# A change to a kernel

A Trainium2 kernel in Tile for eight cores. Each change is traced through the code before it is run; then its result is given, and at the end why.

## The inputs

From the reference program:

~~~python
kernel_name = 'mk_flamingo_gated_d1_seqx_r4_d9c9ec'
~~~

The reference program's inputs, by name, type and shape, before any split over the cores:

~~~text
x: bfloat16 [4, 512, 512]
ctx_1024: bfloat16 [4, 512, 256]
g_xattn: bfloat16 [1]
g_ffn: bfloat16 [1]
L0_xattn_Wq: bfloat16 [128, 256]
L0_xattn_bq: bfloat16 [128]
L0_xattn_Wk: bfloat16 [128, 256]
L0_xattn_bk: bfloat16 [128]
L0_ffn_Wr: bfloat16 [64, 512]
L0_ffn_router_bias: bfloat16 [64]
L0_ffn_affinity: bfloat16 [64, 4]
L0_ffn_te_W1: bfloat16 [256, 512]
L0_ffn_te_b1: bfloat16 [256]
L0_ffn_te_W2: bfloat16 [4, 256]
L0_ffn_te_b2: bfloat16 [4]
L0_ffn_Wg: bfloat16 [64, 512, 128]
L0_ffn_Wu: bfloat16 [64, 512, 128]
L0_ffn_Wd: bfloat16 [64, 128, 512]
L0_ffn_Sg: bfloat16 [2, 512, 512]
L0_ffn_Su: bfloat16 [2, 512, 512]
L0_ffn_Sd: bfloat16 [2, 512, 512]
~~~

## The kernel

This version passes the check below. Lines that stand in the diff are not repeated here, as marked.

~~~python
import numpy as np
import concourse.bass as bass
from concourse import mybir
from concourse.libnrt import (
    PhysicalAddress,
    get_dma_mask_from_physical,
    logical_to_physical_core_id,
)
from concourse.kernels.custom_comms.operand import DstId, remote_transfer
from concourse.masks import make_identity
dt = mybir.dt
BF, FH, F32 = dt.bfloat16, dt.float16, dt.float32
ACT = mybir.ActivationFunctionType
ALU = mybir.AluOpType
AX = mybir.AxisListType
ENG = mybir.EngineType
NT = 4
P = 128
EL = 32
CAP = 24
NG = 8
GE = 4
NX = 4
XPOS = 6
LV = -(-P // CAP) - 1
EDGES = (0, 256, 384, 512)
NQ = len(EDGES) - 1
def input_shard_spec():
    b = ("core_a", "core_b")
    return {
        "x": (b, None, None),
        "ctx_1024": (b, None, None),
        "L0_ffn_Wg": ("hbm", None, None),
        "L0_ffn_Wu": ("hbm", None, None),
        "L0_ffn_Wd": ("hbm", None, None),
        "L0_ffn_Sg": ("hbm", None, None),
        "L0_ffn_Su": ("hbm", None, None),
        "L0_ffn_Sd": ("hbm", None, None),
    }
def kernel(tc, ins, outs):
    nc = tc.nc
    with (
        tc.sbuf_pool(name="keep", bufs=1) as keep,
        tc.psum_pool(name="ps", bufs=1) as ps,
        tc.manual_schedule(engines={ENG.PE, ENG.DVE, ENG.Activation}),
    ):
        body(tc, nc, ins, outs[0], keep, ps)
def body(tc, nc, ins, out, keep, ps):
    I = {k.replace("L0_xattn_", "").replace("L0_ffn_", ""): v for k, v in ins.items()}
    sync, act, pool, dve, pe = nc.sync, nc.scalar, nc.gpsimd, nc.vector, nc.tensor
    mid_cm = tc.sbuf_pool(name="mid", bufs=1)
    mid = mid_cm.__enter__()
    attn_cm = tc.sbuf_pool(name="attn", bufs=1)
    ap = attn_cm.__enter__()
    def PT(shape, dtype, tag):
        return ps.tile(shape, dtype, name=tag, tag=tag, bufs=4 if tag == "acc" else 2)
    def pbc(a, n=P):
        return a.partition_broadcast(n)
    def row(a):
        return a.rearrange("(o n) -> o n", o=1)
    idb = keep.tile([P, P], BF, name="idb")
# ... lines 62 to 79 stand in the diff
    w1_sb = ap.tile([P, 2, 512], BF, name="w1_sb")
    w2_sb = ap.tile([4, 256], BF, name="w2_sb")
    b1_sb = ap.tile([1, 256], BF, name="b1_sb")
    b2_sb = ap.tile([1, 4], BF, name="b2_sb")
    g2 = keep.tile([P, 2], BF, name="g2")
    sync.dma_start(out=g2[:, 0:1], in_=pbc(I["g_xattn"][:]))
    sync.dma_start(out=g2[:, 1:2], in_=pbc(I["g_ffn"][:]))
    sync.dma_start(out=w1_sb[:], in_=I["te_W1"][:, :].rearrange("(c p) d -> p c d", p=P))
    sync.dma_start(out=w2_sb[:], in_=I["te_W2"][:, :])
    sync.dma_start(out=b1_sb[:], in_=row(I["te_b1"][:]))
    sync.dma_start(out=b2_sb[:], in_=row(I["te_b2"][:]))
    mhalf = keep.tile([P, NT], F32, name="mhalf")
    pool.memset(mhalf[:], -0.5)
    h = (pool.partition_id()) % 2
    wr_sb = ap.tile([64, 512], BF, name="wr_sb")
    rb_sb = ap.tile([P, 64], BF, name="rb_sb")
    af_sb = ap.tile([P, 64, 4], BF, name="af_sb")
    for i, off in ((0, h * 32), (1, 32 - h * 32)):
        pool.dma_start(out=wr_sb[i * 32:(i + 1) * 32, :], in_=I["Wr"][bass.ds(off, 32), :])
        pool.dma_start(out=rb_sb[:, i * 32:(i + 1) * 32], in_=pbc(I["router_bias"][bass.ds(off, 32)]))
        pool.dma_start(out=af_sb[:, i * 32:(i + 1) * 32, :], in_=pbc(I["affinity"][bass.ds(off, 32), :]))
    sg_sb = keep.tile([P, 4, 512], BF, name="sg_sb")
    su_sb = keep.tile([P, 4, 512], BF, name="su_sb")
    sd_sb = keep.tile([P, 4, 512], BF, name="sd_sb", tag="sd")
    sync.dma_start(out=sg_sb[:], in_=I["Sg"][0, :, :].rearrange("(p k) f -> p k f", k=4))
    sync.dma_start(out=su_sb[:], in_=I["Su"][0, :, :].rearrange("(p k) f -> p k f", k=4))
    wg_all = keep.tile([P, EL, 4, 128], BF, name="wg_all")
    wu_all = keep.tile([P, EL, 4, 128], BF, name="wu_all")
    wd_all = keep.tile([P, EL, 512], BF, name="wd_all")
    for g in range(NG):
        es = slice(g * GE, (g + 1) * GE)
        sync.dma_start(out=wg_all[:, es], in_=I["Wg"][es, :, :].rearrange("e (p k) f -> p e k f", k=4))
        sync.dma_start(out=wu_all[:, es], in_=I["Wu"][es, :, :].rearrange("e (p k) f -> p e k f", k=4))
        sync.dma_start(out=wd_all[:, es], in_=I["Wd"][es, :, :].rearrange("e f d -> f e d"))
        if g == 0:
            sync.dma_start(out=sd_sb[:], in_=I["Sd"][0, :, :].rearrange("(j p) d -> p j d", p=P))
    ups = keep.tile([P, P], FH, name="ups")
    pool.memset(ups[:], 1.0)
    pool.affine_select(out=ups[:], in_=ups[:], compare_op=ALU.is_gt, fill=0.0, base=0,
                       pattern=[[1, P]], channel_multiplier=-1)
    one1 = keep.tile([P, P], FH, name="one1")
    pool.memset(one1[:], 1.0)
    avg = keep.tile([P, 1], FH, name="avg")
    pool.memset(avg[:], 1.0 / 512)
    ctab = np.zeros((P, 32 + 32 + LV + NX + 40), np.float32)
    ctab[:, :32] = np.where(np.arange(32) < CAP, np.arange(1, 33), -1.0)
    ctab[:, 32:64] = np.arange(32)
    ctab[:, 64:64 + LV] = CAP * np.arange(1, LV + 1)
    ctab[:, 64 + LV:64 + LV + NX] = np.arange(1, NX + 1)
    ctab[:, 64 + LV + NX:] = NX * np.arange(40)
    iota_t = nc.inline_tensor(ctab)
    consts = keep.tile([P, ctab.shape[1]], F32, name="consts")
    pool.dma_start(out=consts[:], in_=iota_t[:, :])
    iota = consts[:, 0:32]
    eidx = consts[:, 32:64]
    lvls = consts[:, 64:64 + LV]
    xidx = consts[:, 64 + LV:64 + LV + NX]
    rnds = consts[:, 64 + LV + NX:]
    flat = keep.tile([P, NT, 512], FH, name="flat")
    flatT = keep.tile([P, 4, 512], FH, name="flatT", tag="fT")
    x1h = keep.tile([P, NT, 512], FH, name="x1h")
    tg = keep.tile([P, 2], F32, name="tg")
    wsel = keep.tile([P, NT, EL], F32, name="wsel")
    pos1 = keep.tile([P, NT, EL], F32, name="pos1")
    cumf = keep.tile([P, LV, EL], F32, name="cumf")
    rbase = keep.tile([P, 1], F32, name="rbase")
    nr_i = keep.tile([1, 1], dt.int32, name="nr_i")
    hsh = keep.tile([P, 4, 512], BF, name="hsh", tag="hsh")
    ctxT = ap.tile([P, 2, 512], BF, name="ctxT")
    wqT = ap.tile([P, 2, P], BF, name="wqT")
    wkT = ap.tile([P, 2, P], BF, name="wkT")
    qT = ap.tile([P, 512], F32, name="qT")
    kT = ap.tile([P, 512], F32, name="kT")
    bqkf = ap.tile([P, 2], F32, name="bqkf")
    pw = PT([P, 4, P], BF, "w")
    for c in range(2):
        pe.transpose(pw[:, c, :], wq_sb[:, c * P:(c + 1) * P], idb[:])
    for c in range(2):
        pe.transpose(pw[:, 2 + c, :], wk_sb[:, c * P:(c + 1) * P], idb[:])
    pcs = []
    for c in range(2):
        pc = PT([P, 4, P], BF, "gu")
        for t in range(NT):
            pe.transpose(pc[:, t, :], ctx_sb[:, t, c * P:(c + 1) * P], idb[:])
        pcs.append(pc)
    act.copy(out=wqT[:], in_=pw[:, 0:2, :])
    dve.tensor_copy(out=wkT[:], in_=pw[:, 2:4, :])
    act.copy(out=ctxT[:, 0, :], in_=pcs[0][:].rearrange("p t f -> p (t f)"))
    dve.tensor_copy(out=ctxT[:, 1, :], in_=pcs[1][:].rearrange("p t f -> p (t f)"))
    dve.tensor_copy(out=bqkf[:], in_=bqk[:])
    pq = PT([P, 512], F32, "w")
    pk = PT([P, 512], F32, "gu")
    for c in range(2):
        pe.matmul(pq[:], lhsT=wqT[:, c, :], rhs=ctxT[:, c, :], start=c == 0, stop=c == 1)
    for c in range(2):
        pe.matmul(pk[:], lhsT=wkT[:, c, :], rhs=ctxT[:, c, :], start=c == 0, stop=c == 1)
    act.activation(out=qT[:], in_=pq[:], func=ACT.Identity, bias=bqkf[:, 0:1])
    dve.tensor_scalar(out=kT[:], in0=pk[:], scalar1=bqkf[:, 1:2], scalar2=None, op0=ALU.add)
    act.activation(out=tg[:], in_=g2[:], func=ACT.Tanh)
    en = []
    for m in range(NT):
        p_ = PT([P, 512], F32, "acc")
        pe.matmul(p_[:], lhsT=qT[:, m * P:(m + 1) * P], rhs=kT[:], start=True, stop=True)
        en.append(p_)
    xln = ap.tile([P, NT, 512], FH, name="xln")
    mv = ap.tile([P, NT, 2], F32, name="mv")
    def ln1_stats(t):
        st = ap.tile([P, 6], F32, name=f"st{t}")
        dve.bn_stats(out=st[:], in_=x_sb[:, t, :])
        dve.bn_aggr(out=mv[:, t, :], in_=st[:])
    rs1_ = ap.tile([P, NT], F32, name="rs1_")
    ve1 = ap.tile([P, NT], F32, name="ve1")
    def ln1_rstd(a, b):
        pool.tensor_scalar(out=ve1[:, a:b], in0=mv[:, a:b, 1], scalar1=1e-5, scalar2=None, op0=ALU.add)
        pool.tensor_tensor(out=rs1_[:, a:b], in0=ve1[:, a:b], in1=mhalf[:, a:b], op=ALU.pow)
    def ln1_apply(t):
        dve.tensor_scalar(out=xln[:, t, :], in0=x_sb[:, t, :], scalar1=mv[:, t, 0:1], scalar2=rs1_[:, t:t + 1],
                          op0=ALU.subtract, op1=ALU.mult)
    attT = ap.tile([P, 4, 512], FH, name="attT")
    xlnT = ap.tile([P, 4, 512], FH, name="xlnT")
    nm = ap.tile([P, NT], F32, name="nm")
    zs = ap.tile([P, NT], F32, name="zs")
    rz = ap.tile([P, NT], F32, name="rz")
    prs, p16s = [], []
    def soft_max(m):
        dve.tensor_reduce(out=nm[:, m:m + 1], in_=en[m][:], axis=AX.X, op=ALU.max, negate=True)
        pr = ap.tile([P, 512], F32, name="pr", tag="pr", bufs=2)
        act.activation(out=pr[:], in_=en[m][:], func=ACT.Exp, bias=nm[:, m:m + 1], accum_out=zs[:, m:m + 1])
        prs.append(pr)
    def soft_scale(m):
        dve.reciprocal(out=rz[:, m:m + 1], in_=zs[:, m:m + 1])
        p16 = ap.tile([P, 512], FH, name="p16", tag="p16", bufs=2)
        dve.tensor_scalar(out=p16[:], in0=prs[m][:], scalar1=rz[:, m:m + 1], scalar2=None, op0=ALU.mult)
        px = PT([P, 4, P], FH, "w")
        for n in range(4):
            pe.transpose(px[:, n, :], p16[:, n * P:(n + 1) * P], idh[:])
        (act.copy if m != 2 else dve.tensor_copy)(out=attT[:, :, m * P:(m + 1) * P], in_=px[:])
    wrT = ap.tile([P, 4, 64], BF, name="wrT")
    w2T = ap.tile([P, 2, 4], BF, name="w2T")
    w1T = ap.tile([P, 4, 2, P], BF, name="w1T")
    def tr_w1(c):
        pw = PT([P, 4, P], BF, "w")
        for k in range(4):
            pe.transpose(pw[:, k, :], w1_sb[:, c, k::4], idb[:])
        act.copy(out=w1T[:, :, c, :], in_=pw[:])
    def tr_wr():
        pw = PT([P, 4, 64], BF, "gu")
        for k in range(4):
            pe.transpose(pw[:, k, :], wr_sb[:, k::4], idb[:64, :64])
        act.copy(out=wrT[:], in_=pw[:])
        pw = PT([P, 2, 4], BF, "gu")
# ... lines 231 to 279 stand in the diff
    def x1_norm(t):
        dve.tensor_scalar(out=flat[:, t, :], in0=x1[:, t, :], scalar1=sx[:, t, 1:2], scalar2=sx[:, t, 3:4],
                          op0=ALU.add, op1=ALU.mult)
        for k in range(4):
            pe.matmul(pmean[:, k:k + 1], lhsT=flat[:, t, k::4], rhs=avg[:], start=t == 0 and k == 0,
                      stop=t == NT - 1 and k == 3, skip_group_check=True)
        px = PT([P, 4, P], FH, "w")
        for k in range(4):
            pe.transpose(px[:, k, :], flat[:, t, k::4], idh[:])
        return px
    def x1_tr(t, px):
        (act.copy if t < 3 else dve.tensor_copy)(out=flatT[:, :, t * P:(t + 1) * P], in_=px[:])
    dve.memset(pmean[:], 0.0)
    x1_sum(0)
# ... lines 294 to 301 stand in the diff
    x1_tr(2, px2)
    px3 = x1_norm(3)
    meanT = ap.tile([P, 4], FH, name="meanT")
    dve.tensor_copy(out=meanT[:], in_=pmean[:])
    ph1 = PT([P, 2], F32, "gu")
    for c in range(2):
        for k in range(4):
            pe.matmul(ph1[:, c:c + 1], lhsT=w1T[:, k, c, :], rhs=meanT[:, k:k + 1], start=k == 0, stop=False)
        pe.matmul(ph1[:, c:c + 1], lhsT=b1_sb[0:1, c * P:(c + 1) * P], rhs=one1[0:1, 0:1], start=False, stop=True)
    h1 = ap.tile([P, 2], FH, name="h1")
    act.activation(out=h1[:], in_=ph1[:], func=ACT.Gelu)
    x1_tr(3, px3)
    afh = ap.tile([P, 64, 4], F32, name="afh")
    pool.tensor_scalar(out=afh[:], in0=af_sb[:], scalar1=0.5, scalar2=None, op0=ALU.mult)
    plg = PT([P, NT, 64], F32, "acc")
    for t in range(NT):
        for k in range(4):
            pe.matmul(plg[:, t, :], lhsT=flatT[:, k, t * P:(t + 1) * P], rhs=wrT[:, k, :], start=k == 0, stop=k == 3)
    ptl = PT([P, 4], F32, "gu")
    for c in range(2):
        pe.matmul(ptl[:], lhsT=h1[:, c:c + 1].to_broadcast([P, P]), rhs=w2T[:, c, :], start=c == 0, stop=False)
    pe.matmul(ptl[:], lhsT=one1[0:1, :], rhs=b2_sb[0:1, :], start=False, stop=True)
    sh_ps = {}
    def shared_mm(j, which, tag):
        w_ = (sg_sb, su_sb)[which]
        p_ = PT([P, 512], F32, tag)
        for k in range(4):
            pe.matmul(p_[:], lhsT=w_[:, k, j * P:(j + 1) * P], rhs=flatT[:, k, :], start=k == 0, stop=k == 3)
        sh_ps[j, which] = p_
    def shared_act(j):
        sl = mid.tile([P, 512], F32, name="sls", tag="sls", bufs=1)
        act.activation(out=sl[:], in_=sh_ps[j, 0][:], func=ACT.Silu)
        dve.scalar_tensor_tensor(out=hsh[:, j, :], in0=sl[:], scalar=tg[:, 1:2], in1=sh_ps[j, 1][:],
                                 op0=ALU.mult, op1=ALU.mult)
    shared_mm(0, 0, "acc")
    shared_mm(0, 1, "acc")
    shared_mm(1, 0, "acc")
    tnm = ap.tile([P, 1], F32, name="tnm")
    dve.tensor_reduce(out=tnm[:], in_=ptl[:], axis=AX.X, op=ALU.max, negate=True)
    te = ap.tile([P, 4], F32, name="te")
    tz = ap.tile([P, 1], F32, name="tz")
# ... lines 343 to 359 stand in the diff
    mloc = mid.tile([P, NT, EL], FH, name="mloc")
# ... lines 361 to 403 stand in the diff
        fl = mid.tile([P, LV, EL], F32, name="fl")
        dve.tensor_tensor(out=fl[:], in0=ce[:].unsqueeze(1).broadcast_to([P, LV, EL]),
                          in1=lvls.unsqueeze(2).broadcast_to([P, LV, EL]), op=ALU.is_gt)
        cu = mid.tile([P, LV, EL], F32, name="cu")
        f2 = fl[:].rearrange("p j e -> p (j e)")
        dve.tensor_tensor_scan(out=cu[:].rearrange("p j e -> p (j e)"), data0=f2, data1=f2, initial=0.0,
                               op0=ALU.add, op1=ALU.max)
        pool.tensor_tensor(out=cumf[:], in0=cu[:], in1=fl[:], op=ALU.mult)
        nrf = mid.tile([P, 40], F32, name="nrf")
        dve.tensor_scalar(out=nrf[:], in0=rnds, scalar1=cu[:, LV - 1, EL - 1:EL], scalar2=None, op0=ALU.is_lt)
        nrs = mid.tile([1, 1], F32, name="nrs")
        dve.tensor_reduce(out=nrs[:], in_=nrf[0:1, :], axis=AX.X, op=ALU.add)
        dve.tensor_copy(out=nr_i[:], in_=nrs[:])
        pool.memset(rbase[:], 0.0)
    attn_cm.__exit__(None, None, None)
    with tc.sbuf_pool(name="moe", bufs=1) as mp:
        rx = [mp.tile([P, 7, NT, EDGES[q + 1] - EDGES[q]], BF, name=f"rx{q}") for q in range(NQ)]
        packs = {}
        def packed(kind, n):
            shape, dtype = ([GE, NT, 32], BF) if kind == "hb" else ([GE, P], FH)
            if n != "f" and n >= 5:
                if kind not in packs:
                    tag = "hsh" if kind == "hb" else "sd"
                    packs[kind] = keep.tile([P, 4] + shape, dtype, name=f"{kind}p", tag=tag)
                    if kind == "hb":
                        pool.memset(packs[kind][:], 0.0)
                return packs[kind][:, n - 5]
            t_ = (mid if n != "f" and n < 2 else mp).tile([P] + shape, dtype, name=f"{kind}{n}")
            if kind == "hb":
                pool.memset(t_[:], 0.0)
            return t_[:]
        def shared_down(t):
            pe.matmul(acc[t][:], lhsT=idh[:], rhs=x1h[:, t, :], start=True, stop=False, skip_group_check=True)
            for j in range(4):
# ... lines 438 to 449 stand in the diff
                for t in range(NT):
                    pe.matmul(px[:, :, t, :], lhsT=flat[:, t, k::4], rhs=self.sel[:, :, t, :CAP],
                              start=True, stop=True)
                (act.copy if k % 2 else dve.tensor_copy)(
                    out=self.XT[:, k].rearrange("p e t s -> p (e t s)"), in_=px[:].rearrange("p e t s -> p (e t s)"))
# ... lines 455 to 467 stand in the diff
                act.activation(out=sl[:], in_=self.pgu[:, 0], func=ACT.Silu)
# ... lines 469 to 484 stand in the diff
                pool.tensor_tensor(
                    out=selw[:], in0=self.sel[:],
                    in1=self.wts.rearrange("p t e -> p e t").unsqueeze(3).broadcast_to([P, GE, NT, 32]),
                    op=ALU.mult)
                pst = PT([P, GE, P], FH, "w")
# ... lines 490 to 507 stand in the diff
            oh = mp.tile([P, NX, LV, EL], FH, name="oh")
            dve.tensor_tensor(out=oh[:], in0=cr[:].unsqueeze(1).broadcast_to([P, NX, LV, EL]),
                              in1=xidx.unsqueeze(2).unsqueeze(3).broadcast_to([P, NX, LV, EL]), op=ALU.is_equal)
            ohe = mp.tile([P, NX, EL], F32, name="ohe")
            dve.tensor_reduce(out=ohe[:], in_=oh[:].rearrange("p x j e -> p x e j"), axis=AX.X, op=ALU.add)
            pool.tensor_tensor(out=oh[:], in0=oh[:],
                               in1=lvls.unsqueeze(1).unsqueeze(3).broadcast_to([P, NX, LV, EL]), op=ALU.mult)
            bx = mp.tile([P, NX], F32, name="bx")
            tmp = mp.tile([P, NX, EL], F32, name="tmpe")
            pool.tensor_tensor(out=tmp[:], in0=ohe[:], in1=eidx.unsqueeze(1).broadcast_to([P, NX, EL]), op=ALU.mult)
            big = mp.tile([P, NT, NX, EL], FH, name="big")
            bigw = mp.tile([P, NT, NX, EL], FH, name="bigw")
            for t in range(NT):
                pool.tensor_tensor(out=big[:, t], in0=ohe[:], in1=pos1[:, t].unsqueeze(1).broadcast_to([P, NX, EL]), op=ALU.mult)
# ... lines 522 to 528 stand in the diff
            exf = mp.tile([1, NX], F32, name="exf")
            dve.tensor_reduce(out=exf[:], in_=tmp[0:1], axis=AX.X, op=ALU.add)
            dve.tensor_copy(out=ex[:], in_=exf[:])
            px_ = mp.tile([P, NT, NX], F32, name="posx")
            wx_ = mp.tile([P, NT, NX], F32, name="wx")
# ... lines 534 to 539 stand in the diff
                return (wg_all[:, d].rearrange("p o k f -> p (o k) f"), wu_all[:, d].rearrange("p o k f -> p (o k) f"),
                        wd_all[:, d, :].rearrange("p o d -> p (o d)"))
# ... lines 542 to 620 stand in the diff
                first = arm.logical - rank
                def phys(lg_):
                    return logical_to_physical_core_id(lg_ % 128, arm.node_id_4, trn_type="TRN2")
                root = phys(first)
                pa = PhysicalAddress.from_phys(root)
                if rank:
                    cc.remote_dma_fused([remote_transfer(
                        dst_ids=[DstId(rid=pa.rid, pnc=pa.pnc)],
                        dma_engine_mask=get_dma_mask_from_physical(arm.pa.phys, root),
                        remote_sem=cc.sems[q].sem,
                        src=pb[q].rearrange("p t d -> p (t d)"),
                        dst=rx[q][:, rank - 1].rearrange("p t d -> p (t d)"))])
                else:
# ... lines 634 to 674 stand in the diff
~~~

## The check

Each version is built for the chip and then run in the instruction-level simulator with its race detector on. The run must end, and the outputs must be finite and agree with the reference within bounds. A version can fail by a data race, a semaphore race, a deadlock, NaN or inf, wrong values, a read of memory that it has not written, or a refusal by the build. The simulator fills memory that was never written with NaN and refuses most reads of bytes that still belong to an earlier tile. Tile gives a tile its slot at its first write; tiles of one tag take their slots in the order in which the code first writes them, while other ready work may be reordered; a deadlock over slots is found when the kernel is built.

## Change 1, to the kernel above

~~~diff
--- before.py
+++ after.py
@@ -62,18 +62,26 @@
     make_identity(nc, idb[:])
     idh = keep.tile([P, P], FH, name="idh")
     make_identity(nc, idh[:])
-    warm = keep.tile([P, 1], F32, name="warm")
-    dve.memset(warm[:], 0.0)
-    act.activation(out=warm[:], in_=warm[:], func=ACT.Exp)
     ctx_sb = ap.tile([P, NT, 256], BF, name="ctx_sb")
     wq_sb = ap.tile([P, 256], BF, name="wq_sb")
     wk_sb = ap.tile([P, 256], BF, name="wk_sb")
     x_sb = ap.tile([P, NT, 512], BF, name="x_sb")
-    sync.dma_start(out=wq_sb[:], in_=I["Wq"][:, :])
-    sync.dma_start(out=ctx_sb[:], in_=I["ctx_1024"][0, :, :].rearrange("(t p) c -> p t c", p=P))
+    act.dma_start(out=wq_sb[:], in_=I["Wq"][:, :])
     act.dma_start(out=wk_sb[:], in_=I["Wk"][:, :])
     for t in range(0, NT, 2):
+        sync.dma_start(out=ctx_sb[:, t:t + 2], in_=I["ctx_1024"][0, t * P:t * P + 256, :].rearrange("(t p) c -> p t c", p=P))
+    for t in range(0, NT, 2):
         sync.dma_start(out=x_sb[:, t:t + 2], in_=I["x"][0, t * P:t * P + 256, :].rearrange("(t p) c -> p t c", p=P))
+    warm = keep.tile([P, 1], F32, name="warm")
+    dve.memset(warm[:], 0.0)
+    act.activation(out=warm[:], in_=warm[:], func=ACT.Exp)
+    zero = ap.tile([P, 512], BF, name="zero")
+    dve.memset(zero[:], 0.0)
+    def keep_warm(n, tag="acc"):
+        pz = PT([P, 512], F32, tag)
+        for _ in range(n):
+            pe.matmul(pz[:], lhsT=zero[:, :P], rhs=zero[:], start=True, stop=True)
+    keep_warm(5)
     bqk = ap.tile([P, 2], BF, name="bqk")
     act.dma_start(out=bqk[:, 0:1], in_=I["bq"][:].rearrange("(p o) -> p o", o=1))
     act.dma_start(out=bqk[:, 1:2], in_=I["bk"][:].rearrange("(p o) -> p o", o=1))
@@ -231,49 +239,53 @@
         for c in range(2):
             pe.transpose(pw[:, c, :], w2_sb[:, c * P:(c + 1) * P], idb[:4, :4])
         act.copy(out=w2T[:], in_=pw[:])
-    ln1_stats(0)
-    ln1_stats(1)
-    ln1_rstd(0, 2)
-    ln1_stats(2)
-    soft_max(0)
-    ln1_stats(3)
-    ln1_rstd(2, 4)
-    soft_max(1)
-    tr_w1(0)
-    ln1_apply(0)
-    ln1_apply(1)
-    soft_scale(0)
-    soft_max(2)
-    tr_w1(1)
-    ln1_apply(2)
-    ln1_apply(3)
-    soft_scale(1)
-    soft_max(3)
-    tr_wr()
-    act.activation(out=warm[:], in_=warm[:], func=ACT.Gelu)
-    for k in range(4):
+    def xln_tr(k, eng):
         px = PT([P, 4, P], FH, "gu")
         for t in range(NT):
             pe.transpose(px[:, t, :], xln[:, t, k * P:(k + 1) * P], idh[:])
-        (act.copy if k % 2 else dve.tensor_copy)(out=xlnT[:, k, :], in_=px[:].rearrange("p t f -> p (t f)"))
-        if k == 1:
-            soft_scale(2)
+        eng(out=xlnT[:, k, :], in_=px[:].rearrange("p t f -> p (t f)"))
+    ln1_stats(0)
+    tr_w1(0)
+    ln1_stats(1)
+    ln1_rstd(0, 2)
+    soft_max(0)
+    tr_w1(1)
+    ln1_stats(2)
+    soft_max(1)
+    tr_wr()
+    soft_scale(0)
+    ln1_stats(3)
+    ln1_rstd(2, 4)
+    soft_max(2)
+    soft_scale(1)
+    ln1_apply(0)
+    ln1_apply(1)
+    soft_max(3)
+    ln1_apply(2)
+    ln1_apply(3)
+    xln_tr(0, dve.tensor_copy)
+    xln_tr(1, act.copy)
+    soft_scale(2)
+    xln_tr(2, dve.tensor_copy)
+    xln_tr(3, act.copy)
+    xm = [PT([P, 512], F32, "acc") for _ in range(NT)]
+    for t in range(NT):
+        for n in range(4):
+            pe.matmul(xm[t][:, :256], lhsT=xlnT[:, n, t * P:(t + 1) * P], rhs=attT[:, n, :256], start=n == 0, stop=n == 3)
     soft_scale(3)
+    act.activation(out=warm[:], in_=warm[:], func=ACT.Gelu)
     x1 = ap.tile([P, NT, 512], F32, name="x1")
     sx = ap.tile([P, NT, 4], F32, name="sx")
     pmean = PT([P, 4], F32, "gu")
-    xm = []
     for t in range(NT):
-        pm = PT([P, 512], F32, "acc")
         for n in range(4):
-            pe.matmul(pm[:], lhsT=xlnT[:, n, t * P:(t + 1) * P], rhs=attT[:, n, :], start=n == 0, stop=n == 3)
-        xm.append(pm)
+            pe.matmul(xm[t][:, 256:], lhsT=xlnT[:, n, t * P:(t + 1) * P], rhs=attT[:, n, 256:], start=n == 0, stop=n == 3)
     def x1_sum(t):
         pm = xm[t]
         dve.scalar_tensor_tensor(out=x1[:, t, :], in0=pm[:], scalar=tg[:, 0:1], in1=x_sb[:, t, :],
                                  op0=ALU.mult, op1=ALU.add, accum_out=sx[:, t, 0:1])
         dve.tensor_scalar(out=sx[:, t, 1:2], in0=sx[:, t, 0:1], scalar1=-1.0 / 512, scalar2=None, op0=ALU.mult)
-        sq = ap.tile([P, 512], F32, name="sq", tag="sq", bufs=2)
+        sq = ap.tile([P, 512], F32, name="sq", tag="sq", bufs=1)
         act.activation(out=sq[:], in_=x1[:, t, :], func=ACT.Square, bias=sx[:, t, 1:2], accum_out=sx[:, t, 2:3])
         pool.tensor_scalar(out=sx[:, t, 2:3], in0=sx[:, t, 2:3], scalar1=1.0 / 512, scalar2=1e-5, op0=ALU.mult, op1=ALU.add)
         pool.tensor_tensor(out=sx[:, t, 3:4], in0=sx[:, t, 2:3], in1=mhalf[:, 0:1], op=ALU.pow)
@@ -294,8 +306,8 @@
     x1_sum(1)
     x1_sum(2)
     px0 = x1_norm(0)
+    x1_sum(3)
     x1_tr(0, px0)
-    x1_sum(3)
     px1 = x1_norm(1)
     x1_tr(1, px1)
     px2 = x1_norm(2)
@@ -343,17 +355,20 @@
     act.activation(out=te[:], in_=ptl[:], func=ACT.Exp, bias=tnm[:], accum_out=tz[:])
     for t in range(NT):
         act.mul(out=x1h[:, t, :], in_=x1[:, t, :], mul=0.5)
+    rbf = mid.tile([P, 64], F32, name="rbf")
+    pool.tensor_copy(out=rbf[:], in_=rb_sb[:])
     dom = mid.tile([P, 64], F32, name="dom")
-    dve.tensor_scalar(out=dom[:], in0=afh[:, :, 0], scalar1=te[:, 0:1], scalar2=None, op0=ALU.mult)
-    for q in range(1, 4):
-        dve.scalar_tensor_tensor(out=dom[:], in0=afh[:, :, q], scalar=te[:, q:q + 1], in1=dom[:],
-                                 op0=ALU.mult, op1=ALU.add)
+    domt = mid.tile([P, 64, 4], F32, name="domt")
+    dve.tensor_tensor(out=domt[:], in0=afh[:], in1=te[:].unsqueeze(1).broadcast_to([P, 64, 4]), op=ALU.mult)
     trz = mid.tile([P, 1], F32, name="trz")
     dve.reciprocal(out=trz[:], in_=tz[:])
+    dve.tensor_reduce(out=dom[:], in_=domt[:], axis=AX.X, op=ALU.add)
     domb = ap.tile([P, 64], F32, name="domb")
     dve.scalar_tensor_tensor(out=domb[:], in0=dom[:], scalar=trz[:], in1=rb_sb[:], op0=ALU.mult, op1=ALU.add)
     se = mid.tile([P, NT, 64], F32, name="se")
     dve.tensor_tensor(out=se[:], in0=plg[:], in1=domb[:].unsqueeze(1).broadcast_to([P, NT, 64]), op=ALU.add)
+    lg = mid.tile([P, NT, 64], F32, name="lg")
+    pool.tensor_tensor(out=lg[:], in0=se[:], in1=rbf[:].unsqueeze(1).broadcast_to([P, NT, 64]), op=ALU.subtract)
     t8 = mid.tile([P, NT, 8], F32, name="t8")
     for t in range(NT):
         dve.max(out=t8[:, t, :], in_=se[:, t, :])
@@ -361,43 +376,39 @@
     dve.tensor_tensor(out=mloc[:], in0=se[:, :, :EL], in1=t8[:, :, 3:4].broadcast_to([P, NT, EL]), op=ALU.is_ge)
     ppos = PT([P, NT, EL], F32, "gu")
     pe.matmul(ppos[:], lhsT=ups[:], rhs=mloc[:], start=True, stop=True)
+    lmx = mid.tile([P, NT], F32, name="lmx")
+    dve.tensor_reduce(out=lmx[:], in_=lg[:], axis=AX.X, op=ALU.max, negate=True)
+    mk = mid.tile([P, NT, 64], FH, name="mk")
+    dve.tensor_tensor(out=mk[:], in0=se[:], in1=t8[:, :, 3:4].broadcast_to([P, NT, 64]), op=ALU.is_ge)
     dve.scalar_tensor_tensor(out=pos1[:], in0=ppos[:], scalar=1.0, in1=mloc[:], op0=ALU.add, op1=ALU.mult)
-    def make_sel(pos, pool_):
-        s = pool_.tile([P, GE, NT, 32], FH, name="sel", tag="sel", bufs=2)
-        dve.tensor_tensor(
+    def make_sel(pos, eng):
+        s = keep.tile([P, GE, NT, 32], FH, name="sel", tag="sel", bufs=3)
+        eng.tensor_tensor(
             out=s[:],
             in0=pos.rearrange("p t e -> p e t").unsqueeze(3).broadcast_to([P, GE, NT, 32]),
             in1=iota.unsqueeze(1).unsqueeze(1).broadcast_to([P, GE, NT, 32]),
             op=ALU.is_equal)
         return s
-    sel0 = make_sel(pos1[:, :, 0:GE], keep)
+    sel0 = make_sel(pos1[:, :, 0:GE], dve)
     pcnt = PT([P, NT, EL], F32, "gu")
     pe.matmul(pcnt[:], lhsT=one1[:], rhs=mloc[:], start=True, stop=True)
-    lg = mid.tile([P, NT, 64], F32, name="lg")
-    lmx = mid.tile([P, NT], F32, name="lmx")
     ee = mid.tile([P, NT, 64], F32, name="ee")
     s2 = mid.tile([P, NT], F32, name="s2")
-    mk = mid.tile([P, NT, 64], FH, name="mk")
     em = mid.tile([P, NT, 64], F32, name="em")
     s1 = mid.tile([P, NT], F32, name="s1")
     rs1 = mid.tile([P, NT], F32, name="rs1")
     ce = mid.tile([P, EL], F32, name="ce")
     def w_logits():
-        dve.tensor_scalar(out=dom[:], in0=dom[:], scalar1=trz[:], scalar2=None, op0=ALU.mult)
-        dve.tensor_tensor(out=lg[:], in0=plg[:], in1=dom[:].unsqueeze(1).broadcast_to([P, NT, 64]), op=ALU.add)
-        dve.tensor_reduce(out=lmx[:], in_=lg[:], axis=AX.X, op=ALU.max, negate=True)
         for t in range(NT):
             act.activation(out=ee[:, t, :], in_=lg[:, t, :], func=ACT.Exp, bias=lmx[:, t:t + 1],
                            accum_out=s2[:, t:t + 1])
-        act.activation(out=warm[:], in_=warm[:], func=ACT.Silu)
+        pool.tensor_tensor(out=em[:], in0=ee[:], in1=mk[:], op=ALU.mult)
     def w_weights():
-        dve.tensor_tensor(out=mk[:], in0=se[:], in1=t8[:, :, 3:4].broadcast_to([P, NT, 64]), op=ALU.is_ge)
-        dve.tensor_tensor(out=em[:], in0=ee[:], in1=mk[:], op=ALU.mult)
         dve.tensor_reduce(out=s1[:], in_=em[:], axis=AX.X, op=ALU.add)
         dve.scalar_tensor_tensor(out=s1[:], in0=s2[:], scalar=1e-8, in1=s1[:], op0=ALU.mult, op1=ALU.add)
         dve.reciprocal(out=rs1[:], in_=s1[:])
         dve.tensor_scalar(out=rs1[:], in0=rs1[:], scalar1=tg[:, 1:2], scalar2=None, op0=ALU.mult)
-        dve.tensor_tensor(out=wsel[:], in0=em[:, :, :EL], in1=rs1[:].unsqueeze(2).broadcast_to([P, NT, EL]), op=ALU.mult)
+        pool.tensor_tensor(out=wsel[:], in0=em[:, :, :EL], in1=rs1[:].unsqueeze(2).broadcast_to([P, NT, EL]), op=ALU.mult)
     def x_count():
         dve.tensor_reduce(out=ce[:], in_=pcnt[:].rearrange("p t e -> p e t"), axis=AX.X, op=ALU.max)
     def x_list():
@@ -438,12 +449,12 @@
                 pe.matmul(acc[t][:], lhsT=hsh[:, j, t * P:(t + 1) * P], rhs=sd_sb[:, j, :],
                           start=False, stop=False, skip_group_check=True)
         class Group:
-            def __init__(self, n, pos, wts, weights, sel=None):
+            def __init__(self, n, pos, wts, weights, sel=None, eng=None):
                 self.hb = packed("hb", n)
                 self.ST = packed("ST", n)
                 self.weights = weights
                 self.wts = wts
-                self.sel = sel if sel is not None else make_sel(pos, keep)
+                self.sel = sel if sel is not None else make_sel(pos, eng or dve)
                 self.XT = mid.tile([P, 4, GE, NT, CAP], FH, name="XT", tag="XT", bufs=2)
             def gather(self, k):
                 px = PT([P, GE, NT, CAP], F32, "w")
@@ -455,13 +466,12 @@
             def gu_start(self, gi):
                 self.gi = gi
                 self.pgu = PT([P, 2, 2, NT * CAP], F32, "gu")
-            def gu_mm(self, i):
+            def gu_mm(self, i, q):
                 e = self.gi * 2 + i
-                wg, wu, _ = self.weights(e)
-                for q, w_ in ((0, wg), (1, wu)):
-                    for k in range(4):
-                        pe.matmul(self.pgu[:, q, i], lhsT=w_[:, k, :],
-                                  rhs=self.XT[:, k, e].rearrange("p t s -> p (t s)"), start=k == 0, stop=k == 3)
+                w_ = self.weights(e)[q]
+                for k in range(4):
+                    pe.matmul(self.pgu[:, q, i], lhsT=w_[:, k, :],
+                              rhs=self.XT[:, k, e].rearrange("p t s -> p (t s)"), start=k == 0, stop=k == 3)
             def gu_act(self):
                 gi = self.gi
                 sl = mid.tile([P, 2, NT * CAP], F32, name="sl", tag="sl", bufs=2)
@@ -469,16 +479,15 @@
                 dve.tensor_tensor(out=self.hb[:, 2 * gi:2 * gi + 2, :, :CAP],
                                   in0=sl[:].rearrange("p e (t s) -> p e t s", t=NT),
                                   in1=self.pgu[:, 1].rearrange("p e (t s) -> p e t s", t=NT), op=ALU.mult)
-            def y_start(self, q):
-                self.q, self.w = q, EDGES[q + 1] - EDGES[q]
-                self.Y = mp.tile([P, GE, self.w], BF, name="Y", tag="Y", bufs=4, padded_shape=[P, GE, 256])
+            def y_start(self, lo, hi):
+                self.lo, self.hi, self.w = lo, hi, hi - lo
+                self.Y = mp.tile([P, GE, self.w], BF, name="Y", tag="Y", bufs=6)
             def y(self, e0, tag="w", eng=0):
                 n = 512 // self.w
-                lo, hi = EDGES[self.q], EDGES[self.q + 1]
                 py = PT([P, n, self.w], F32, tag)
                 for i in range(n):
                     pe.matmul(py[:, i], lhsT=self.hb[:, e0 + i].rearrange("p t s -> p (t s)"),
-                              rhs=self.weights(e0 + i)[2][:, lo:hi], start=True, stop=True)
+                              rhs=self.weights(e0 + i)[2][:, self.lo:self.hi], start=True, stop=True)
                 (act.copy if eng else dve.tensor_copy)(out=self.Y[:, e0:e0 + n, :], in_=py[:])
             def st(self):
                 selw = mid.tile([P, GE, NT, 32], FH, name="selw", tag="selw", bufs=2)
@@ -490,18 +499,17 @@
                 for e in range(GE):
                     pe.transpose(pst[:, e, :], selw[:, e].rearrange("p t s -> p (t s)"), idh[:])
                 act.copy(out=self.ST, in_=pst[:])
-            def combine(self, last=False):
-                lo, hi = EDGES[self.q], EDGES[self.q + 1]
+            def combine(self, lo, hi, last=False):
                 for e in range(GE):
                     for t in range(NT):
                         r = slice(t * 32, t * 32 + 32)
-                        pe.matmul(acc[t][:, lo:hi], lhsT=self.ST[r, e, :], rhs=self.Y[r, e, :],
+                        pe.matmul(acc[t][:, lo:hi], lhsT=self.ST[r, e, :], rhs=self.Y[r, e, lo - self.lo:hi - self.lo],
                                   start=False, stop=last and e == GE - 1,
                                   tile_position=(t * 32, 0), skip_group_check=True)
-        def base_group(g, sel=None):
+        def base_group(g, sel=None, eng=None):
             es = slice(g * GE, g * GE + GE)
             return Group(g, pos1[:, :, es], wsel[:, :, es],
-                         lambda e: (wg_all[:, g * GE + e], wu_all[:, g * GE + e], wd_all[:, g * GE + e, :]), sel)
+                         lambda e: (wg_all[:, g * GE + e], wu_all[:, g * GE + e], wd_all[:, g * GE + e, :]), sel, eng)
         def extra_list():
             cr = mp.tile([P, LV, EL], F32, name="cr")
             pool.tensor_scalar(out=cr[:], in0=cumf[:], scalar1=rbase[:], scalar2=None, op0=ALU.subtract)
@@ -522,7 +530,7 @@
                 pool.tensor_tensor(out=bigw[:, t], in0=ohe[:], in1=wsel[:, t].unsqueeze(1).broadcast_to([P, NX, EL]), op=ALU.mult)
             pool.tensor_scalar(out=rbase[:], in0=rbase[:], scalar1=float(NX), scalar2=None, op0=ALU.add)
             return oh, bx, tmp, big, bigw
-        def extra_group(n, lst):
+        def extra_prep(lst):
             oh, bx, tmp, big, bigw = lst
             dve.tensor_reduce(out=bx[:], in_=oh[:].rearrange("p x j e -> p x (j e)"), axis=AX.X, op=ALU.add)
             ex = mp.tile([1, NX], dt.int32, name="ex")
@@ -534,6 +542,9 @@
             dve.tensor_reduce(out=px_[:], in_=big[:], axis=AX.X, op=ALU.add)
             dve.tensor_reduce(out=wx_[:], in_=bigw[:], axis=AX.X, op=ALU.add)
             dve.tensor_tensor(out=px_[:], in0=px_[:], in1=bx[:].unsqueeze(1).broadcast_to([P, NT, NX]), op=ALU.subtract)
+            return px_, wx_, ex
+        def extra_group(n, prep):
+            px_, wx_, ex = prep
             regs = [nc.values_load(ex[0:1, i:i + 1], engines=[ENG.PE], min_val=0, max_val=EL - 1) for i in range(NX)]
             def weights(e):
                 d = bass.ds(regs[e], 1)
@@ -542,79 +553,86 @@
             return Group(n, px_[:], wx_[:], weights)
         def steps(g, nxt, prv):
             if prv is not None:
-                prv.y_start(0)
+                prv.y_start(0, EDGES[1])
             for gi in range(2):
                 g.gu_start(gi)
-                g.gu_mm(0)
+                g.gu_mm(0, 0)
                 if nxt is not None:
                     nxt.gather(2 * gi)
-                g.gu_mm(1)
-                g.gu_act()
+                g.gu_mm(0, 1)
+                if prv is not None:
+                    prv.y(2 * gi, eng=gi)
+                g.gu_mm(1, 0)
                 if nxt is not None:
                     nxt.gather(2 * gi + 1)
-                if prv is not None:
-                    prv.y(2 * gi, eng=gi)
+                g.gu_mm(1, 1)
+                g.gu_act()
             g.st()
         order = list(range(XPOS)) + ["x"] + list(range(XPOS, NG))
         groups = [base_group(0, sel0)]
+        w_logits()
         groups[0].gather(0)
         groups[0].gather(1)
-        w_logits()
         groups[0].gather(2)
         groups[0].gather(3)
+        groups.append(base_group(1, eng=dve))
+        act.activation(out=warm[:], in_=warm[:], func=ACT.Silu)
         shared_mm(1, 1, "acc")
-        groups.append(base_group(1))
+        steps(groups[0], groups[1], None)
+        w_weights()
         shared_act(0)
-        w_weights()
         shared_act(1)
         shared_mm(2, 0, "acc")
         shared_mm(2, 1, "acc")
-        steps(groups[0], groups[1], None)
+        x_count()
         shared_act(2)
-        x_count()
         shared_mm(3, 0, "acc")
         shared_mm(3, 1, "acc")
         x_list()
         shared_act(3)
         lst = extra_list()
         acc = [PT([P, 512], F32, "acc") for _ in range(NT)]
-        for t in range(NT):
-            shared_down(t)
         done = []
+        clear = [(q, r) for q in range(NQ) for r in range(7)]
         for n in range(1, NG + 1):
+            if n == 2:
+                prep = extra_prep(lst)
+            if n == 3:
+                nr = nc.values_load(nr_i[0:1, 0:1], min_val=0, max_val=40)
             if n + 1 <= NG:
                 o = order[n + 1]
-                nxt = extra_group(NG, lst) if o == "x" else base_group(o)
+                nxt = extra_group(NG, prep) if o == "x" else base_group(o)
                 groups.append(nxt)
             else:
                 nxt = None
-            if 2 <= n < 2 + NQ:
-                pool.memset(rx[n - 2][:], 0.0)
+            if n > 2:
+                for q, r in clear[:4]:
+                    pool.memset(rx[q][:, r], 0.0)
+                clear = clear[4:]
             prv = groups[n - 1]
             steps(groups[n], nxt, prv)
-            if prv is not None:
-                done.append(prv)
-            if len(done) == 2:
-                for d in done:
-                    d.combine()
-                done = []
+            if n == 1:
+                for t in range(NT):
+                    shared_down(t)
+            done.append(prv)
+            if len(done) == 3:
+                for d in done[:2]:
+                    d.combine(0, EDGES[1])
+                done = done[2:]
+        assert not clear
         last = groups[-1]
-        last.y_start(0)
+        last.y_start(0, EDGES[1])
         last.y(0, "w", 0)
         last.y(2, "w", 1)
-        nr = nc.values_load(nr_i[0:1, 0:1], min_val=0, max_val=40)
         with tc.If(nr > 1, preferred_fallthrough_block=False):
             with tc.For_i(1, nr):
-                fallback(extra_list, extra_group, steps)
-        done.append(last)
-        for d in done:
-            d.combine(last=d is last)
+                fallback(extra_list, extra_prep, extra_group, steps)
         pball = keep.tile([P, NT * 512], BF, name="pball", tag="fT")
         pb = [pball[:, NT * EDGES[q]:NT * EDGES[q + 1]].rearrange("p (t d) -> p t d", t=NT) for q in range(NQ)]
-        def evac_piece(q):
+        def evac_piece(q, both=True):
             lo, hi = EDGES[q], EDGES[q + 1]
             for t in range(NT):
-                (act.copy if t % 2 else dve.tensor_copy)(out=pb[q][:, t, :], in_=acc[t][:, lo:hi])
+                (act.copy if t % 2 or not both else dve.tensor_copy)(out=pb[q][:, t, :], in_=acc[t][:, lo:hi])
         def send_piece(cc, q):
             for arm in tc.SwitchCoreId([ENG.Pool], n=256):
                 rank = arm.logical % 8
@@ -634,41 +652,44 @@
                     n = sum(bin(get_dma_mask_from_physical(phys(first + r), root)).count("1") for r in range(1, 8))
                     cc.wait_entry_barrier(synchronizes=[rx[q][:]])
                     cc.wait_inc(cc.sems[q], n, acquire=[rx[q][:]])
-        def finish_piece(q):
+        def finish_piece(q, engs=(sync,)):
             lo, hi = EDGES[q], EDGES[q + 1]
             for b in range(4):
                 a0 = pb[q] if b == 0 else rx[q][:, 2 * b - 1]
                 dst = rx[q][:, 2 * b]
                 dve.tensor_tensor(out=dst, in0=a0, in1=rx[q][:, 2 * b], op=ALU.add)
-                sync.dma_start(out=out[b, :, lo:hi].rearrange("(t p) d -> p t d", p=P), in_=dst)
+                engs[b % len(engs)].dma_start(out=out[b, :, lo:hi].rearrange("(t p) d -> p t d", p=P), in_=dst)
+        def y_rest(gs):
+            for i, g in enumerate(gs):
+                g.y_start(EDGES[1], 512)
+                for j in range(2):
+                    g.y(2 * j, ("w", "gu")[i % 2], j)
+        done.append(last)
         with tc.collective(replica_groups=[list(range(8))], shared_outs=[r[:] for r in rx], sems=NQ) as cc:
+            for d in done:
+                d.combine(0, EDGES[1], last=d is last)
             evac_piece(0)
             send_piece(cc, 0)
+            y_rest(groups[:5])
+            for g in groups[:5]:
+                g.combine(EDGES[1], 512)
+            y_rest(groups[5:])
+            finish_piece(0)
             for q in range(1, NQ):
-                todo = []
-                for i, g in enumerate(groups):
-                    g.y_start(q)
-                    for j, e0 in enumerate(range(0, GE, 512 // g.w)):
-                        g.y(e0, ("w", "gu")[i % 2], (i + j) % 2)
-                    todo.append(g)
-                    if len(todo) == 3:
-                        todo.pop(0).combine()
-                for g in todo:
-                    g.combine(last=g is groups[-1])
-                evac_piece(q)
+                for g in groups[5:]:
+                    g.combine(EDGES[q], EDGES[q + 1], last=g is last)
+                evac_piece(q, False)
                 send_piece(cc, q)
-                if q > 1:
-                    finish_piece(q - 2)
-            for q in range(max(NQ - 2, 0), NQ):
-                finish_piece(q)
+            finish_piece(1)
+            finish_piece(2, (sync, act))
     mid_cm.__exit__(None, None, None)
-def fallback(extra_list, extra_group, steps):
-    xg = extra_group("f", extra_list())
+def fallback(extra_list, extra_prep, extra_group, steps):
+    xg = extra_group("f", extra_prep(extra_list()))
     for k in range(4):
         xg.gather(k)
     steps(xg, None, None)
-    for q in range(NQ):
-        xg.y_start(q)
-        for e0 in range(0, GE, 512 // xg.w):
+    for lo, hi in ((0, 256), (256, 512)):
+        xg.y_start(lo, hi)
+        for e0 in (0, 2):
             xg.y(e0)
-        xg.combine()
+        xg.combine(lo, hi)
~~~

### Trace

1. The hunks in diff order.
 - Head: the `Wq` load moves to `act`, `ctx` is split in two, and `warm` moves. New: `zero` (ap) and `keep_warm(5)` in tag "acc".
 - LN/softmax: `xln_tr` is new, the order changes, and `xm` is computed in two column halves. `sq` goes to bufs=1.
 - `x1_sum(3)` moves ahead of `x1_tr(0)`.
 - Router: `rbf` and `domt` are new, `lg` is now made on Pool from `se`, and `lmx` and `mk` are hoisted. `sel` gets bufs=3 in keep. `em` and `wsel` move to Pool.
 - Group: `gu_mm(i, q)`, `y_start(lo, hi)` with `Y` bufs=6, and `combine(lo, hi)`.
 - `extra_prep` is split from `extra_group`.
 - Main order: `w_logits`, `w_weights`, `steps`, `x_count` and `shared_down` move, and the `rx` memsets are split into pieces.
 - Tail: `y_rest`, the combines, the evacuations and the sends are rearranged, and `fallback` follows.

2. Head. `keep_warm` writes `pz` in one "acc" slot from `zero`, which `dve.memset(zero[:], 0.0)` fills first. Does the unread tile hold a slot that `en` needs? "acc" has 4 slots. `en[0..2]` can take the other three, and `en[3]` takes the first after the five matmuls, which have no later user. Both operands are BF and 512 fp32 columns fit one bank. Closed. Each half of `ctx_sb` covers 256 rows as two t-slices, so all four slices are written.

3. Softmax order. `pr` has 2 buffers. `soft_max(2)` makes the third one, and `soft_scale(0)`, the last reader of `prs[0]`, comes before it in the code. `soft_max(3)` follows `soft_scale(1)`. `p16` likewise has each transpose ahead of its reuse. No cycle.

4. `xm` halves. The first half reads `attT[:, n, :256]`, which is m = 0 and 1, and `soft_scale(0)` and `soft_scale(1)` precede it. The second half reads m = 2 and 3 after `soft_scale(3)`. Does the second `start=n == 0` spoil columns 0..255? The Trainium skill's PSUM page says a first matmul clears the bits of the whole 2 KiB bank but not the data. The first half has already had its n == 3 matmul and adds nothing more, so its sums stay. Closed.

5. `x1_sum(3)` earlier: "w" holds px0 and px1, and px2 comes after `x1_tr(0)`. `sq` with one slot is written by ACT only and never read. Closed.

6. Router. `domt` multiplies `afh` [128,64,4] by `te` broadcast, and the reduce over X gives [128,64]. `lg = se - rbf` gives plg + dom·trz, the former value up to rounding. Its Pool operands `se` and `rbf` are SBUF, so the rule that GpSimd has no PSUM access is kept. `em` and `wsel` on Pool also use only SBUF tiles.

7. "gu" slots in the first groups: ppos, pcnt, pgu(gi=0), pgu(gi=1). `pcnt` stays live until `x_count`, now after `steps(groups[0], ...)`. pgu(0) takes the ppos slot after `pos1`, and pgu(1) the same slot after `gu_act` of gi=0, which precedes it. No cycle.

8. Main order, with the data of each call. The new text is `steps(groups[0], groups[1], None)` and then `w_weights()`. The old text had `w_weights()` before that `steps`. What does `steps` read that `w_weights` writes?
 - `base_group(0, sel0)` passes `wsel[:, :, es]` with es = 0..3 as `wts`. This only stores an access pattern.
 - In `steps` the loop runs gi = 0 and 1: `gu_mm`, `gather` and `gu_act`, none touching `wts`.
 - After the loop `g.st()` remains. It runs `pool.tensor_tensor(out=selw[:], in0=self.sel[:], in1=self.wts.rearrange(...)...)`, which reads `wsel[:, :, 0:4]`.

9. Does any line write `wsel` earlier? It is declared `keep.tile([P, NT, EL], F32, name="wsel")`, with bufs=1 and no shared tag. The only write is `pool.tensor_tensor(out=wsel[:], in0=em[:, :, :EL], ...)` inside `w_weights`. `w_logits` does run earlier, but it writes `ee`, `s2` and now `em`, not `wsel`. The other uses of `wsel` are reads: `base_group` and `bigw` in `extra_list`. No memset of `wsel` appears. Lines 343 to 403, where the weights are built, stand whole in the diff and the listing.

10. Can reordering rescue it? Pool is outside `tc.manual_schedule(engines={ENG.PE, ENG.DVE, ENG.Activation})`, so ready Pool work may be reordered. But dependencies come from the traced order. The `st` read is traced first, so the later `wsel` write becomes a write-after-read and is held behind that read. No schedule puts the write first. The tile has not even had the first write that gives it a slot.

11. Consequence: 4 tokens × 4 experts per partition are read from bytes never written. If the run went on, `selw` would hold NaN, go through `pe.transpose` into `ST` of group 0, and reach `acc` through `combine`. For later groups, `steps(groups[1], ...)` runs after `w_weights`, so only group 0 is hit.

12. The loop counts. `clear` has 21 entries, and n = 3..8 takes 4 each, so the assert holds. `done` pairs at n = 3, 5 and 7 are groups (0,1), (2,3) and (4,5). Groups 6, 7 and the last remain for the tail. `shared_down` at n = 1 starts `acc` before the first combine. `prep` is made at n = 2 and used at n = 5 (order[6] is "x"). These close.

13. `Y` with 6 slots: `y_rest(groups[:5])` needs five, and their combines precede the next four. `keep` grows by 1 KiB for `sel` and `mp` by about 4 KiB for `Y`; the total is not formed here.

14. Weighing: the read of `wsel` in group 0's `st` ahead of its only writer is certain on every schedule and comes early. NaN in the output would be its downstream form, and a slot-related build complaint is the less likely face. The forecast is a read of never-written memory.

Verdict before the run: it reads memory that it has not written, or goes out of bounds (chance of passing: 4 in 100).

### Result

The version read memory that it had not written, or went out of bounds.

~~~text
concourse.bass_interp.WorkerFailure: Worker process crashed during simulation: 1 (exit code 1), 2 (exit code 1), 3 (exit code 1), 4 (exit code 1), 5 (exit code 1), 6 (exit code 1), 7 (exit code 1), 8 (exit code 1)
Worker 1 raised RuntimeError: Attempt to read data for sbuf tensor wsel_213 (id: 38) accessed memory that's uninitialized
(The other workers' errors are in this exception's `raised`, and on stderr.)
~~~

## Trying a fix

Steps 8 to 10 found this fault: `wsel_213` in the message is the `wsel` tile that group 0's `g.st()` reads through `self.wts`. The repair must trace `w_weights()` before that read. Swapping the two calls does so and leaves the new Pool work in place.

~~~diff
--- before.py
+++ after.py
@@ -579,6 +579,6 @@
         act.activation(out=warm[:], in_=warm[:], func=ACT.Silu)
         shared_mm(1, 1, "acc")
+        w_weights()
         steps(groups[0], groups[1], None)
-        w_weights()
         shared_act(0)
         shared_act(1)
~~~

The inputs of `w_weights` (`em`, `s2`, `tg`) are all written by then, so `wsel` is whole before `selw` reads it. The swap adds no tile and touches no PSUM slot, so space totals and slot order should stay as in the build that reached the simulator. The remaining risk is a second fault in the rearranged tail or in `fallback`, which the early crash would have hidden. The counts there close by the printed lines. Chance of passing: 82 in 100.

The patched version passed the check.

The run confirms that tracing `w_weights()` before group 0's `st` is enough for the check; the patched version was not run on a chip. The patch cures the fault. It gives up the change's place for `w_weights()` behind `steps(groups[0], groups[1], None)`, so on DVE its lines again precede that call's copies. Postponing only group 0's `g.st()` until after `w_weights()` is another place to mend.

## Why change 1 failed

The deciding rule is program order of write and read, from the code: dependencies follow the traced order, so in straight code, outside a run-time loop, a read traced before the tile's first write can never be given that write. In the kernel before the change, `w_weights()` stood ahead of the first `steps` call and protected the `st` line. On a chip the result would be at risk too: group 0's outputs would be weighted by whatever bytes lay in the slot.

The trace in hindsight. Steps 8 to 10 decided it. Step 9 is loose in "The other uses of `wsel` are reads: `base_group` and `bigw` in `extra_list`": `base_group` only stores a pattern, as step 8 says; the read is in `st`. Step 12's counts hold by list index: at n = 3, 5 and 7 `done` is cut to one, and n = 8 appends `groups[7]`, so `groups[6]` (the extra group), `groups[7]` and the last remain for the tail. The pass of the patched version settles step 13's open space total, and leaves the slot checks of steps 2, 3 and 7 unrefuted.

To carry over. When a call that fills a tile is moved past a helper, check every line inside that helper, including reads through a slice stored earlier in an object, against the tiles that the moved call writes.
